# A change to a kernel

A Trainium2 kernel in raw Bass. Each change is traced through the code before it is run; then its result is given, and at the end why.

## The inputs

From the reference program:

~~~python
kernel_name = 'mk_adj_resnorm_d1_adj_r2_9131c3'
_drawn_inputs = setup_inputs
def setup_inputs(seed: int=0):
    np.random.seed(seed)
    _w = jnp.asarray
    def _rec_inputs():
        import jax
        import jax.numpy as jnp
        _gk = jax.random.key(seed)
        x = -0.0005963 + 1.001 * jax.random.normal(jax.random.fold_in(_gk, 1), (2048, 256), jnp.float32)
        _a = jax.random.bernoulli(jax.random.fold_in(_gk, 2), 0.00390625, (2048, 2048))
        _af = _a.astype(jnp.float32)
        adj = _af
        return (x, adj)
    x, adj = _rec_inputs()
    def _L0_gnn_setup():
        import jax, jax.numpy as jnp
        import numpy as np
        N = 3072
        D_IN = 256
        D_OUT = 256
        DENSITY = 0.005
        key = jax.random.key(seed)
        ks = jax.random.split(key, 12)
        x = jax.random.normal(ks[0], (N, D_IN), dtype=jnp.float32)
        adj_a = (jax.random.uniform(ks[1], (N, N)) < DENSITY).astype(jnp.float32)
        adj_b = (jax.random.uniform(ks[2], (N, N)) < DENSITY).astype(jnp.float32)
        W_sa = jax.random.normal(ks[3], (D_IN, D_OUT), dtype=jnp.float32) * (1.414 / np.sqrt(D_IN + D_OUT))
        a_sa = jax.random.normal(ks[4], (1, 2 * D_OUT), dtype=jnp.float32) * (1.414 / np.sqrt(1 + 2 * D_OUT))
        stdv = 1.0 / np.sqrt(D_OUT)
        W_gcnb = jax.random.uniform(ks[5], (D_IN, D_OUT), minval=-stdv, maxval=stdv, dtype=jnp.float32)
        b_gcnb = jax.random.uniform(ks[6], (D_OUT,), minval=-stdv, maxval=stdv, dtype=jnp.float32)
        s = 1.0 / np.sqrt(2 * D_IN)
        Wa = jax.random.uniform(ks[7], (1, 2 * D_IN), minval=-s, maxval=s, dtype=jnp.float32)
        ba = jax.random.uniform(ks[8], (1,), minval=-s, maxval=s, dtype=jnp.float32)
        Wb = jax.random.uniform(ks[9], (1, 2 * D_IN), minval=-s, maxval=s, dtype=jnp.float32)
        bb = jax.random.uniform(ks[10], (1,), minval=-s, maxval=s, dtype=jnp.float32)
        return {'x': x, 'adj_a': adj_a, 'adj_b': adj_b, 'W_sa': W_sa, 'a_sa': a_sa, 'W_gcnb': W_gcnb, 'b_gcnb': b_gcnb, 'Wa': Wa, 'ba': ba, 'Wb': Wb, 'bb': bb}
    _L0_gnn_all = _L0_gnn_setup()
    _L0_gnn_in = {k: v for k, v in _L0_gnn_all.items() if k in ('W_sa', 'a_sa', 'W_gcnb', 'b_gcnb', 'Wa', 'ba', 'Wb', 'bb')}
    del _L0_gnn_all
    return {'x': x, 'adj': adj, 'L0_gnn_W_sa': _L0_gnn_in['W_sa'], 'L0_gnn_a_sa': _L0_gnn_in['a_sa'], 'L0_gnn_W_gcnb': _L0_gnn_in['W_gcnb'], 'L0_gnn_b_gcnb': _L0_gnn_in['b_gcnb'], 'L0_gnn_Wa': _L0_gnn_in['Wa'], 'L0_gnn_ba': _L0_gnn_in['ba'], 'L0_gnn_Wb': _L0_gnn_in['Wb'], 'L0_gnn_bb': _L0_gnn_in['bb']}
def setup_inputs(seed=0):
    import zlib
    import numpy as np
    out = dict(_drawn_inputs(seed))
    spreads = {}
    factors = {'L0_gnn_a_sa': 2.762, 'L0_gnn_b_gcnb': 8.0, 'L0_gnn_Wa': 2.769}
    for name, (base, spread) in spreads.items():
        noise = np.random.default_rng([zlib.crc32(name.encode()), seed]).standard_normal(out[name].shape)
        drawn = base * np.exp(spread * noise) if base else spread * noise
        out[name] = jnp.asarray(drawn.astype(out[name].dtype))
    for name, factor in factors.items():
        out[name] = (out[name] * factor).astype(out[name].dtype)
    return out
~~~

## The kernel

This version passes the check below. Parts that the changes do not touch are left out, as marked.

~~~python
from contextlib import ExitStack
import concourse.bass as bass
from concourse import mybir
P = 128
F32 = mybir.dt.float32
BF16 = mybir.dt.bfloat16
FP16 = mybir.dt.float16
I32 = mybir.dt.int32
ALU = mybir.AluOpType
ACT = mybir.ActivationFunctionType
AX_X = mybir.AxisListType.X
SLOPE = 0.01
DEN_EPS = 1e-5
LN_EPS = 1e-5
EXP_ROOM = 80.0
ROW_SIZE = 8192.0
EXPONENT = 0x7F800000
CHUNK_BLOCKS = 2
GROUP = 4
def build(nc, x, adj, w_sa, a_sa, w_gcnb, b_gcnb, wa, ba, wb, bb, out):
    n, d = x.shape
    T = n // P
    KH = d // P
    CI = CHUNK_BLOCKS * P
    CHUNKS = n // CI
    GROUPS = T // GROUP
    RC = d + 4
    MC = d + 2
    FROM_G, FROM_H = 0, 1
    S_LEFT, S_RIGHT = d + 2, d + 3
    LOOP_PAIRS = (CHUNKS - 2) // 2
    MATS = 3
# ... lines 33 to 35 left out
    with ExitStack() as ctx:
        def sb(name, shape, dt):
            return ctx.enter_context(nc.sbuf_tensor(name, shape, dt))
        def sem(name):
            return ctx.enter_context(nc.semaphore(name))
        x_sb = sb("x_sb", [P, T, d], F32)
        adj_raw = sb("adj_raw", [P, 2, CHUNK_BLOCKS, n], F32)
# ... lines 43 to 49 left out
        xT = sb("xT", [P, 2, d], F32)
# ... lines 51 to 86 left out
        y_out = sb("y_out", [P, 2, d], F32)
        a_bc = y[:, :, :].rearrange("p b d -> p (b d)")
        a_prod = mix[:, 0, :]
        tp_bank = [ctx.enter_context(nc.psum_tensor(f"tp_bank{i}", [P, 512], F32)) for i in range(2)]
        sums = ctx.enter_context(nc.psum_tensor("sums", [P, 2 * MATS, 512], F32))
        acc = [sums[:, i, :] for i in range(2 * MATS)]
        proj_bank = [acc[1], acc[2]]
        adj0_bank, s_bank = acc[4], acc[5]
        w_loaded = sem("w_loaded")
        w_sa_loaded = sem("w_sa_loaded")
        a_loaded = sem("a_loaded")
        small_loaded = sem("small_loaded")
        x_loaded = [sem(f"x_loaded{g}") for g in range(GROUPS)]
        adj_loaded = [sem(f"adj_loaded{i}") for i in range(2)]
        consts_zeroed = sem("consts_zeroed")
# ... lines 102 to 108 left out
        xT_ready = sem("xT_ready")
# ... lines 110 to 120 left out
        s_row_ready = sem("s_row_ready")
        adjT_in_psum = sem("adjT_in_psum")
        a_ready = sem("a_ready")
        ac_ready = sem("ac_ready")
        b_ready = sem("b_ready")
        c_ready = sem("c_ready")
        a_sums_ready = sem("a_sums_ready")
        sums_ready = sem("sums_ready")
        sums_read = sem("sums_read")
# ... lines 130 to 143 left out
        rstd_ready = sem("rstd_ready")
        out_ready = sem("out_ready")
        out_stored = [sem(f"out_stored{b}") for b in range(2)]
        def adj_bf16(par, b, t):
            words = adj_raw[:, par, b, :].bitcast(BF16).rearrange("p (m two) -> p m two", two=2)
            return words[:, t * P:(t + 1) * P, 1]
        def is_first(c):
            return isinstance(c, int) and c == 0
        def tp_slot(bank, u):
            return bank[:, :].bitcast(BF16)[:, u * CI:(u + 1) * CI]
        block = ctx.enter_context(nc.Block())
        @block.sync
        def _(sp):
            def load_adj(c, par):
                for b in range(CHUNK_BLOCKS):
                    sp.dma_start(adj_raw[:, par, b, :], adj_v[bass.ds(c * CHUNK_BLOCKS + b, 1), :, :]
                                 .rearrange("q p m -> p (q m)")).then_inc(adj_loaded[par], 16)
            def store_chunk(c):
                for b in range(CHUNK_BLOCKS):
                    sp.wait_ge(out_ready, c * CHUNK_BLOCKS + b + 1)
                    sp.dma_start(out_v[bass.ds(c * CHUNK_BLOCKS + b, 1), :, :].rearrange("q p d -> p (q d)"),
                                 y_out[:, b, :]).then_inc(out_stored[b], 16)
            def step(c, par, load):
                if load:
                    sp.wait_ge(adjT_in_psum, (c + 2) * GROUPS)
                    load_adj(c + 3, 1 - par)
                store_chunk(c)
            def load_x(t0, t1, done):
                sp.dma_start(x_sb[:, t0:t1, :], x_v[:, t0:t1, :]).then_inc(done, 16)
            load_x(0, 1, row0_loaded)
            sp.dma_start(w_all[:, FROM_G, :, 0:d], w_gcnb.rearrange("(k p) n -> p k n", p=P)).then_inc(w_loaded, 16)
            sp.dma_start(w_all[:, FROM_H, :, 0:d], w_sa.rearrange("(k p) n -> p k n", p=P)).then_inc(w_sa_loaded, 16)
            sp.dma_start(a_bc, a_sa[0, :].partition_broadcast(P)).then_inc(a_loaded, 16)
            load_x(1, GROUP, x_loaded[0])
            for g in range(1, GROUPS):
                load_x(g * GROUP, (g + 1) * GROUP, x_loaded[g])
            load_adj(0, 0)
            load_adj(1, 1)
            sp.wait_ge(adjT_in_psum, GROUPS)
            load_adj(2, 0)
            with sp.Fori(0, (CHUNKS - 4) // 2) as k:
                for par in range(2):
                    step(2 * k + par, par, True)
            for c in range(CHUNKS - 4, CHUNKS):
                step(c, c % 2, c + 3 < CHUNKS)
            for b in range(CHUNK_BLOCKS):
                sp.wait_ge(out_stored[b], 16 * CHUNKS)
        @block.tensor
        def _(pe):
            pe.wait_ge(consts_ready, 2)
            def transpose_x(t):
                if t == 0:
                    pe.wait_ge(row0_loaded, 16)
                elif t % GROUP == 0 or t == 1:
                    pe.wait_ge(x_loaded[t // GROUP], 16)
                if t >= 2:
                    pe.wait_ge(xT_ready, t - 1)
                for k in range(KH):
                    mm = nc.tensor.transpose(tp_bank[t % 2][:, k * P:(k + 1) * P],
                                             x_sb[:, t, k * P:(k + 1) * P], ident_f[:, :])
                mm.then_inc(xT_in_psum, 1)
            def project(t):
                pe.wait_ge(xT_ready, t + 1)
                for part in (FROM_G, FROM_H):
                    if t:
                        pe.wait_ge(proj_ready, 2 * t - 1 + part)
                    for k in range(KH):
                        mm = nc.tensor.matmul(proj_bank[part][:, 0:RC], xT[:, t % 2, k * P:(k + 1) * P],
                                              w_all[:, part, k, :], start=(k == 0), stop=(k == KH - 1))
                    mm.then_inc(proj_in_psum, 1)
            def spread_s_left(t):
                if t % GROUP == 0 and t:
                    pe.wait_ge(s_row_ready, t // GROUP)
                for k in range(KH):
                    mm = nc.tensor.matmul(s_bank[:, (t % GROUP) * P:(t % GROUP + 1) * P], w_left[:, k, :],
                                          xT[:, t % 2, k * P:(k + 1) * P], start=(k == 0), stop=(k == KH - 1))
                mm.then_inc(s_row_in_psum, 1)
            def transpose_group(c, par, rnd, g, bank):
                if g == 0:
                    pe.wait_ge(adj_loaded[par], 16 * CHUNK_BLOCKS * rnd)
                for u in range(GROUP):
                    for b in range(CHUNK_BLOCKS):
                        mm = nc.tensor.transpose(tp_slot(bank, u)[:, b * P:(b + 1) * P],
                                                 adj_bf16(par, b, g * GROUP + u), ident_b[:, :])
                mm.then_inc(adjT_in_psum, 1)
            def products_a(g):
                pe.wait_ge(a_ready, g + 1)
                for t in range(g * GROUP, (g + 1) * GROUP):
                    pe.wait_ge(high_ready[0], t + 1)
                    pe.wait_ge(low_ready[0], t + 1)
                    for b in range(CHUNK_BLOCKS):
                        for half in range(2):
                            mm = nc.tensor.matmul(acc[b * MATS][:, 0:MC], left[:, 0, 0, t, b * P:(b + 1) * P],
                                                  right[:, 0, t, half, :], start=(t == 0 and half == 0),
                                                  stop=(t == T - 1 and half == 1))
                if g == GROUPS - 1:
                    mm.then_inc(a_sums_ready, CHUNK_BLOCKS)
            transpose_x(0)
            pe.wait_ge(w_loaded, 16 * 3)
            pe.wait_ge(pad_ready, 1)
            for t in range(T):
                if t + 1 < T:
                    transpose_x(t + 1)
                if t == 0:
                    pe.wait_ge(w_vecs_ready, 2 * KH)
                project(t)
                if t == 0:
                    pe.wait_ge(w_left_ready, KH)
                spread_s_left(t)
                if t % GROUP == 0 and t:
                    g = t // GROUP - 1
                    if g:
                        products_a(g - 1)
                        pe.wait_ge(ac_ready, g)
                    transpose_group(0, 0, 1, g, adj0_bank)
            pe.wait_ge(ac_ready, GROUPS - 1)
            transpose_group(0, 0, 1, GROUPS - 1, adj0_bank)
            products_a(GROUPS - 2)
            products_a(GROUPS - 1)
            def product(c, par, b, m, first):
                for t in range(T):
                    g = t // GROUP
                    if b == 0 and t % GROUP == 0:
                        pe.wait_ge((a_ready, b_ready, c_ready)[m], c * GROUPS + g + 1)
                    if first:
                        pe.wait_ge(high_ready[m], t + 1)
                        pe.wait_ge(low_ready[m], t + 1)
                    for half in range(2):
                        mm = nc.tensor.matmul(acc[b * MATS + m][:, 0:MC],
                                              left[:, par, m, t, b * P:(b + 1) * P],
                                              right[:, m, t, half, :],
                                              start=(t == 0 and half == 0), stop=(t == T - 1 and half == 1))
                if m == 0:
                    mm.then_inc(a_sums_ready, 1)
                if m == MATS - 1:
                    mm.then_inc(sums_ready, 1)
            def next_group(k, par, g):
                pe.wait_ge(ac_ready, (2 * k + par + 1) * GROUPS + g - 1)
                transpose_group(2 * k + par + 1, 1 - par, k + par + 1, g, tp_bank[g % 2])
            def step(k, par, nxt):
                c = 2 * k + par
                for b in range(CHUNK_BLOCKS):
                    for m in range(MATS):
                        if nxt and b * MATS + m < GROUPS:
                            next_group(k, par, b * MATS + m)
                        if m == 0:
                            pe.wait_ge(sums_read, c * CHUNK_BLOCKS + b - 1)
                        product(c, par, b, m, False)
            pe.wait_ge(proj_ready, 2 * T)
            pe.wait_ge(s_row_ready, GROUPS)
            next_group(0, 0, 0)
            next_group(0, 0, 1)
            for m in (1, 2):
                for b in range(CHUNK_BLOCKS):
                    product(0, 0, b, m, b == 0)
                    if m == 1:
                        next_group(0, 0, 2 + b)
            for m in range(MATS):
                for b in range(CHUNK_BLOCKS):
                    if m == 0:
                        pe.wait_ge(sums_read, b + 1)
                    product(1, 1, b, m, False)
                    if m * CHUNK_BLOCKS + b < GROUPS:
                        next_group(0, 1, m * CHUNK_BLOCKS + b)
            with pe.Fori(1, LOOP_PAIRS) as k:
                for par in range(2):
                    step(k, par, True)
            step(LOOP_PAIRS, 0, True)
            step(LOOP_PAIRS, 1, False)
        @block.scalar
        def _(act):
            for col, row in ((d, wa), (d + 1, wb)):
                act.dma_start(w_all[:, :, :, col:col + 1],
                              row.rearrange("a (s k p) -> p s k a", p=P, k=KH),
                              allow_slow_non_contiguous=True).then_inc(w_loaded, 16)
            act.dma_start(b_bc[:, :], b_gcnb.partition_broadcast(P)).then_inc(small_loaded, 16)
            act.dma_start(gate_b[:, 0:1], ba.partition_broadcast(P)).then_inc(small_loaded, 16)
            act.dma_start(gate_b[:, 1:2], bb.partition_broadcast(P)).then_inc(small_loaded, 16)
            def copy_xT(t):
                act.wait_ge(xT_in_psum, t + 1)
                if t >= 2:
                    act.wait_ge(s_row_in_psum, t - 1)
                nc.scalar.activation(xT[:, t % 2, :], tp_bank[t % 2][:, 0:d], ACT.Copy).then_inc(xT_ready, 1)
            def copy_proj(t):
                for part in (FROM_G, FROM_H):
                    act.wait_ge(proj_in_psum, 2 * t + part + 1)
                    nc.scalar.activation(proj[:, t, part, :], proj_bank[part][:, 0:RC],
                                         ACT.Copy).then_inc(proj_ready, 1)
            def exps(g):
                ts = slice(g * GROUP, (g + 1) * GROUP)
                act.wait_ge(clip_ready, g + 1)
                nc.scalar.activation(p_raw[:, ts], s_clip[:, ts, 1], ACT.Exp, scale=-1.0)
                nc.scalar.activation(p_top[:, ts], s_clip[:, ts, 1], ACT.Exp, scale=-1.0)
                nc.scalar.activation(q_raw[:, ts], proj[:, ts, FROM_H, S_RIGHT], ACT.Exp,
                                     scale=-SLOPE).then_inc(exps_ready, 1)
            def high_a(t):
                act.wait_ge(scale_a_ready, 1)
                nc.scalar.activation(right[:, 0, t, 0, :], proj[:, t, FROM_G, 0:MC], ACT.Copy,
                                     scale=scale[:, 0, t:t + 1]).then_inc(high_ready[0], 1)
            def copy_a(par, t, bank):
                return nc.scalar.activation(left[:, par, 0, t, :], tp_slot(bank, t % GROUP), ACT.Copy,
                                            scale=row_pow[:, t:t + 1])
            def copy_ac(par, t, bank):
                return nc.scalar.activation(left[:, par, 2, t, :], tp_slot(bank, t % GROUP), ACT.Copy,
                                            scale=left_c[:, t:t + 1])
            def copy_a_first(t):
                g = t // GROUP
                act.wait_ge(scale_a_ready, 2)
                act.wait_ge(scale_bc_ready, g + 1)
                act.wait_ge(adjT_in_psum, g + 1)
                a, ac = copy_a(0, t, adj0_bank), copy_ac(0, t, adj0_bank)
                if t % GROUP == GROUP - 1:
                    a.then_inc(a_ready, 1)
                    ac.then_inc(ac_ready, 1)
            def copy_s_row(g):
                act.wait_ge(s_row_in_psum, (g + 1) * GROUP)
                nc.scalar.activation(s_left_row[:, g * 512:(g + 1) * 512], s_bank, ACT.Copy).then_inc(s_row_ready, 1)
            def after(g, u):
                if u == 0:
                    exps(g)
                high_a(g * GROUP + u)
                if u > 0:
                    copy_a_first(g * GROUP + u - 1)
                if u == GROUP - 1:
                    copy_a_first(g * GROUP + u)
            copy_xT(0)
            for t in range(T):
                if t + 1 < T:
                    copy_xT(t + 1)
                copy_proj(t)
                if t % GROUP == GROUP - 1:
                    copy_s_row(t // GROUP)
                if t >= GROUP:
                    after(t // GROUP - 1, t % GROUP)
            for u in range(GROUP):
                after(GROUPS - 1, u)
            nc.scalar.activation(u_raw[:, 0, :], s_clip[:, :, 0], ACT.Exp, scale=-1.0)
            nc.scalar.activation(u_raw[:, 1, :], proj[:, :, FROM_H, S_LEFT], ACT.Exp, scale=-SLOPE).then_inc(u_ready, 1)
            def copy_group(c, par, g, recycled):
                if g == 0 and recycled:
                    act.wait_ge(sums_ready, (c - 1) * CHUNK_BLOCKS)
                act.wait_ge(adjT_in_psum, c * GROUPS + g + 1)
                for u in range(GROUP):
                    a = copy_a(par, g * GROUP + u, tp_bank[g % 2])
                a.then_inc(a_ready, 1)
                for u in range(GROUP):
                    ac = copy_ac(par, g * GROUP + u, tp_bank[g % 2])
                ac.then_inc(ac_ready, 1)
            def gate_ab(c, b):
                q = c * CHUNK_BLOCKS + b
                act.wait_ge(z_ready, q + 1)
                nc.scalar.activation(attn[:, b, :], z[:, b, :], ACT.Sigmoid).then_inc(attn_ready, 1)
                act.wait_ge(attn_ready, q + 1)
                nc.scalar.activation(xb[:, b, :], xb[:, b, :], ACT.Copy,
                                     scale=attn[:, b, 1:2]).then_inc(xb_gated_ready, 1)
            def squash(c, b):
                q = c * CHUNK_BLOCKS + b
                act.wait_ge(sums_read, q + 1)
                nc.scalar.activation(mix[:, b, :], mix[:, b, :], ACT.Sigmoid).then_inc(sig_ready, 1)
            def step(c, par, nxt, recycled=True):
                if nxt:
                    copy_group(c + 1, 1 - par, 0, recycled)
                gate_ab(c, 0)
                if nxt:
                    for g in range(1, GROUPS):
                        copy_group(c + 1, 1 - par, g, recycled)
                squash(c, 0)
                gate_ab(c, 1)
                squash(c, 1)
            for g in range(GROUPS):
                copy_group(1, 1, g, False)
            for b in range(CHUNK_BLOCKS):
                gate_ab(0, b)
            for b in range(CHUNK_BLOCKS):
                squash(0, b)
            for g in range(GROUPS):
                copy_group(2, 0, g, True)
            for b in range(CHUNK_BLOCKS):
                gate_ab(1, b)
            for b in range(CHUNK_BLOCKS):
                squash(1, b)
            with act.Fori(1, LOOP_PAIRS) as k:
                for par in range(2):
                    step(2 * k + par, par, True)
            step(CHUNKS - 2, 0, True)
            step(CHUNKS - 1, 1, False)
        @block.vector
        def _(dve):
# ... lines 432 to 450 left out
            nc.vector.tensor_reduce(w_max[:, 0:1], w_all[:, :, :, 0:d + 2].rearrange("p s k c -> p (s k) c"),
                                    mybir.AxisListType.XY, ALU.max, apply_absolute_value=True).then_inc(w_max_part, 1)
            steps = [0]
            def settled(op):
                steps[0] += 1
                op.then_inc(cols, 1)
                dve.wait_ge(cols, steps[0])
            dve.wait_ge(row0_loaded, 16)
            for g in range(GROUPS):
                dve.wait_ge(x_loaded[g], 16)
                op = nc.vector.tensor_reduce(x_max[:, g * GROUP:(g + 1) * GROUP],
                                             x_sb[:, g * GROUP:(g + 1) * GROUP, :], AX_X, ALU.max,
                                             apply_absolute_value=True)
            dve.wait_ge(w_max_ready, 1)
            settled(op)
            settled(nc.vector.tensor_scalar(row_bound[:, :], x_max[:, :], w_max[:, 1:2], float(d), ALU.mult, ALU.mult))
            settled(nc.vector.tensor_scalar(row_top[:, :], row_bound[:, :], 1.0, None, ALU.max))
            settled(nc.vector.tensor_scalar(row_inv[:, :].bitcast(I32), row_top[:, :].bitcast(I32),
                                            EXPONENT, EXPONENT, ALU.bitwise_and, ALU.bitwise_xor))
            nc.vector.tensor_scalar(scale[:, 0, :], row_inv[:, :], ROW_SIZE / 2, None,
                                    ALU.mult).then_inc(scale_a_ready, 1)
            nc.vector.tensor_scalar(row_pow[:, :].bitcast(I32), row_top[:, :].bitcast(I32), EXPONENT, None,
                                    ALU.bitwise_and).then_inc(scale_a_ready, 1)
            def columns(g):
                t0, t1 = g * GROUP, (g + 1) * GROUP
                dve.wait_ge(proj_ready, 2 * t1)
                nc.vector.tensor_scalar(s_clip[:, t0:t1, :], proj[:, t0:t1, FROM_H, S_LEFT:S_RIGHT + 1],
                                        -EXP_ROOM, EXP_ROOM, ALU.max, ALU.min).then_inc(clip_ready, 1)
                nc.vector.tensor_scalar(s_neg[:, t0:t1], proj[:, t0:t1, FROM_H, S_RIGHT], -1.0, None, ALU.mult)
                dve.wait_ge(scale_a_ready, 2)
                dve.wait_ge(exps_ready, g + 1)
                settled(nc.vector.reciprocal(p_rec[:, t0:t1], p_top[:, t0:t1]))
                settled(nc.vector.tensor_tensor(p_rest[:, t0:t1], p_raw[:, t0:t1], p_rec[:, t0:t1], ALU.mult))
                nc.vector.tensor_tensor(left_c[:, t0:t1], row_pow[:, t0:t1], p_top[:, t0:t1], ALU.mult)
                nc.vector.tensor_tensor(scale[:, 1, t0:t1], q_raw[:, t0:t1], scale[:, 0, t0:t1], ALU.mult)
                nc.vector.tensor_tensor(scale[:, 2, t0:t1], p_rest[:, t0:t1], scale[:, 0, t0:t1],
                                        ALU.mult).then_inc(scale_bc_ready, 1)
                dve.wait_ge(scale_bc_ready, g + 1)
                settled(nc.vector.tensor_copy(right[:, 1:3, t0:t1, 0, d], scale[:, 1:3, t0:t1]))
                nc.vector.tensor_tensor(right[:, 1:3, t0:t1, 1, d], scale[:, 1:3, t0:t1],
                                        right[:, 1:3, t0:t1, 0, d], ALU.subtract)
            def low(m, t):
                part, width = (FROM_G, MC) if m == 0 else (FROM_H, d)
                dve.wait_ge(high_ready[m], t + 1)
                nc.vector.scalar_tensor_tensor(out=right[:, m, t, 1, 0:width], in0=proj[:, t, part, 0:width],
                                               scalar=scale[:, m, t:t + 1], in1=right[:, m, t, 0, 0:width],
                                               op0=ALU.mult, op1=ALU.subtract).then_inc(low_ready[m], 1)
            def gate(m, c, par, g, recycled=True):
                if g == 0 and recycled:
                    dve.wait_ge(sums_ready, (c - 1) * CHUNK_BLOCKS)
                dve.wait_ge(a_ready if m == 1 else ac_ready, c * GROUPS + g + 1)
                s_row = s_left_row[:, bass.ds(c * CI, CI)]
                for u in range(GROUP):
                    t = g * GROUP + u
                    op = nc.vector.scalar_tensor_tensor(out=left[:, par, m, t, :], in0=s_row,
                                                        scalar=s_neg[:, t:t + 1],
                                                        in1=left[:, par, 0 if m == 1 else 2, t, :],
                                                        op0=ALU.is_lt if m == 1 else ALU.is_ge, op1=ALU.mult)
                op.then_inc(b_ready if m == 1 else c_ready, 1)
            def from_a(c, b):
                q = c * CHUNK_BLOCKS + b
                acc_a = acc[b * MATS]
                dve.wait_ge(a_sums_ready, q + 1)
                gate_q = gate_x[:, bass.ds(q, 1), :].rearrange("p q s -> p (q s)")
                nc.vector.scalar_tensor_tensor(out=z[:, b, :], in0=acc_a[:, d:d + 2], scalar=1.0 / ROW_SIZE,
                                               in1=gate_q, op0=ALU.mult, op1=ALU.add)
                nc.vector.scalar_tensor_tensor(out=xb[:, b, :], in0=acc_a[:, 0:d], scalar=1.0 / ROW_SIZE,
                                               in1=b_bc[:, :], op0=ALU.mult, op1=ALU.add).then_inc(z_ready, 1)
            def from_bc(c, b):
                q = c * CHUNK_BLOCKS + b
                acc_b, acc_c = acc[b * MATS + 1], acc[b * MATS + 2]
                dve.wait_ge(sums_ready, q + 1)
                uv_q = uv[:, bass.ds(q, 1), :].rearrange("p q s -> p (q s)")
                nc.vector.tensor_tensor(den_b[:, b, :], acc_b[:, d:d + 1], uv_q[:, 1:2],
                                        ALU.mult).then_inc(den_b_ready, 1)
                dve.wait_ge(den_b_ready, q + 1)
                nc.vector.scalar_tensor_tensor(out=den[:, b, :], in0=acc_c[:, d:d + 1], scalar=uv_q[:, 0:1],
                                               in1=den_b[:, b, :], op0=ALU.mult, op1=ALU.add).then_inc(den_ready, 1)
                dve.wait_ge(den_ready, 2 * q + 1)
                nc.vector.tensor_scalar(den[:, b, :], den[:, b, :], DEN_EPS, None, ALU.add).then_inc(den_ready, 1)
                dve.wait_ge(den_ready, 2 * q + 2)
                nc.vector.reciprocal(rden[:, b, :], den[:, b, :]).then_inc(rden_ready, 1)
                dve.wait_ge(rden_ready, q + 1)
                dve.wait_ge(attn_ready, q + 1)
                nc.vector.tensor_scalar(alpha[:, b, :], uv_q, rden[:, b, :], attn[:, b, 0:1], ALU.mult,
                                        ALU.mult).then_inc(alpha_ready, 1)
                dve.wait_ge(alpha_ready, q + 1)
                dve.wait_ge(xb_gated_ready, q + 1)
                nc.vector.scalar_tensor_tensor(out=mix[:, b, :], in0=acc_b[:, 0:d], scalar=alpha[:, b, 1:2],
                                               in1=xb[:, b, :], op0=ALU.mult,
                                               op1=ALU.add).then_inc(mix_b_ready, 1)
                dve.wait_ge(mix_b_ready, q + 1)
                nc.vector.scalar_tensor_tensor(out=mix[:, b, :], in0=acc_c[:, 0:d], scalar=alpha[:, b, 0:1],
                                               in1=mix[:, b, :], op0=ALU.mult, op1=ALU.add).then_inc(sums_read, 1)
            def statistics(c, b):
                q = c * CHUNK_BLOCKS + b
                dve.wait_ge(y_ready, q + 1)
                nc.vector.bn_stats(stats[:, b, :], y[:, b, :]).then_inc(stats_ready, 1)
                if b > 0 or not is_first(c):
                    normalise(c, 0) if b else normalise(c - 1, 1)
                else:
                    dve.wait_ge(stats_ready, q + 1)
                nc.vector.bn_aggr(mean_var[:, b, :], stats[:, b, :]).then_inc(mean_var_ready, 1)
                dve.wait_ge(mean_var_ready, q + 1)
                nc.vector.tensor_scalar(var_eps[:, b, :], mean_var[:, b, 1:2], LN_EPS, None,
                                        ALU.add).then_inc(var_eps_ready, 1)
            def normalise(c, b, more=True):
                q = c * CHUNK_BLOCKS + b
                if more:
                    dve.wait_ge(stats_ready, q + 2)
                dve.wait_ge(rstd_ready, q + 1)
                if not is_first(c):
                    dve.wait_ge(out_stored[b], 16 * c)
                nc.vector.tensor_scalar(y_out[:, b, :], y[:, b, :], mean_var[:, b, 0:1], rstd[:, b, :],
                                        ALU.subtract, ALU.mult).then_inc(out_ready, 1)
            def step(c, par, nxt):
                def gates(g):
                    if nxt:
                        gate(1, c + 1, 1 - par, g)
                        gate(2, c + 1, 1 - par, g)
                gates(0)
                statistics(c - 1, 1)
                from_a(c, 0)
                gates(1)
                gates(2)
                from_bc(c, 0)
                gates(3)
                statistics(c, 0)
                from_a(c, 1)
                from_bc(c, 1)
            def lows(m, g):
                for t in range(g * GROUP, (g + 1) * GROUP):
                    low(m, t)
            nc.vector.memset(right[:, 1:3, :, :, d + 1:d + 2], 0.0)
            columns(0)
            columns(1)
            for m in range(MATS):
                lows(m, 0)
            dve.wait_ge(s_row_ready, 1)
            gate(1, 0, 0, 0, recycled=False)
            gate(2, 0, 0, 0, recycled=False)
            columns(2)
            for m in range(MATS):
                lows(m, 1)
            gate(1, 0, 0, 1)
            gate(2, 0, 0, 1)
            columns(3)
            lows(0, 2)
            lows(0, 3)
            for m in (1, 2):
                for g in (2, 3):
                    lows(m, g)
                    gate(m, 0, 0, g)
            dve.wait_ge(u_ready, 1)
            dve.wait_ge(small_loaded, 16 * 3)
            nc.vector.tensor_scalar(uv[:, :, :], u_raw[:, :, :].rearrange("p s t -> p t s"), 1.0 / ROW_SIZE, None,
                                    ALU.mult).then_inc(cols, 1)
            for s in range(2):
                nc.vector.tensor_scalar(gate_x[:, :, s:s + 1], proj[:, :, FROM_H, d + s:d + s + 1],
                                        gate_b[:, s:s + 1], None, ALU.add).then_inc(cols, 1)
            dve.wait_ge(cols, steps[0] + 3)
            dve.wait_ge(s_row_ready, GROUPS)
            from_a(0, 0)
            from_a(0, 1)
            for g in range(GROUPS):
                gate(1, 1, 1, g, recycled=False)
            from_bc(0, 0)
            gate(2, 1, 1, 0)
            statistics(0, 0)
            from_bc(0, 1)
            for g in range(1, GROUPS):
                gate(2, 1, 1, g)
            statistics(0, 1)
            gate(1, 2, 0, 0)
            gate(2, 2, 0, 0)
            from_a(1, 0)
            from_a(1, 1)
            for g in range(1, GROUPS):
                gate(1, 2, 0, g)
                gate(2, 2, 0, g)
            from_bc(1, 0)
            statistics(1, 0)
            from_bc(1, 1)
            with dve.Fori(1, LOOP_PAIRS) as k:
                for par in range(2):
                    step(2 * k + par, par, True)
            step(CHUNKS - 2, 0, True)
            step(CHUNKS - 1, 1, False)
            statistics(CHUNKS - 1, 1)
            normalise(CHUNKS - 1, 1, more=False)
        @block.gpsimd
        def _(pool):
# ... lines 643 to 649 left out
            def high(m, t):
                nc.gpsimd.tensor_tensor(right[:, m, t, 0, 0:d], proj[:, t, FROM_H, 0:d],
                                        scale[:, m, t:t + 1].to_broadcast([P, d]), ALU.mult).then_inc(high_ready[m], 1)
# ... lines 653 to 655 left out
            for g in range(GROUPS):
                pool.wait_ge(scale_bc_ready, g + 1)
                for m in (1, 2):
                    for t in range(g * GROUP, (g + 1) * GROUP):
                        high(m, t)
            def finish(c, b, recycled):
                q = c * CHUNK_BLOCKS + b
                pool.wait_ge(sig_ready, q + 1)
                if recycled:
                    pool.wait_ge(out_ready, q - 1)
                nc.gpsimd.tensor_tensor(y[:, b, :], x_sb[:, bass.ds(q, 1), :].rearrange("p q d -> p (q d)"),
                                        mix[:, b, :], ALU.add).then_inc(y_ready, 1)
                pool.wait_ge(var_eps_ready, q + 1)
                nc.gpsimd.tensor_tensor(rstd[:, b, :], var_eps[:, b, :], minus_half[:, :],
                                        ALU.pow).then_inc(rstd_ready, 1)
# ... lines 671 to 675 left out
_INS = ["x", "adj", "L0_gnn_W_sa", "L0_gnn_a_sa", "L0_gnn_W_gcnb", "L0_gnn_b_gcnb",
        "L0_gnn_Wa", "L0_gnn_ba", "L0_gnn_Wb", "L0_gnn_bb"]
def kernel(**inputs):
# ... lines 679 to 684 left out
    for name in _INS:
        a = _np.ascontiguousarray(inputs[name])
        arrays[f"in_{name}_dram"] = a
        args.append(nc.dram_tensor(f"in_{name}_dram", a.shape, _mybir.dt.from_np(a.dtype), kind="ExternalInput").ap())
    o = nc.dram_tensor("out_dram", tuple(inputs["x"].shape), _mybir.dt.float32, kind="ExternalOutput").ap()
# ... lines 690 to 693 left out
~~~

## The check

Each version is built for the chip and then run in the instruction-level simulator with its race detector on. The run must end, and the outputs must be finite and agree with the reference within bounds. A version can fail by a data race, a semaphore race, a deadlock, NaN or inf, wrong values, a read of memory that it has not written, or a refusal by the build. The simulator fills memory that was never written with NaN and refuses most reads of bytes that still belong to an earlier tile.

## Change 1, to the kernel above

~~~diff
--- before.py
+++ after.py
@@ -90,8 +90,10 @@
         tp_bank = [ctx.enter_context(nc.psum_tensor(f"tp_bank{i}", [P, 512], F32)) for i in range(2)]
         sums = ctx.enter_context(nc.psum_tensor("sums", [P, 2 * MATS, 512], F32))
         acc = [sums[:, i, :] for i in range(2 * MATS)]
+        x_bank = tp_bank[0]
         proj_bank = [acc[1], acc[2]]
-        adj0_bank, s_bank = acc[4], acc[5]
+        first_bank = [acc[4], tp_bank[1]]
+        s_bank = acc[5]
         w_loaded = sem("w_loaded")
         w_sa_loaded = sem("w_sa_loaded")
         a_loaded = sem("a_loaded")
@@ -147,6 +149,11 @@
         def adj_bf16(par, b, t):
             words = adj_raw[:, par, b, :].bitcast(BF16).rearrange("p (m two) -> p m two", two=2)
             return words[:, t * P:(t + 1) * P, 1]
+        def group_count(c, g):
+            return 2 * g + c + 1 if isinstance(c, int) and c < 2 else c * GROUPS + g + 1
+        def gate_count(c, g):
+            turns = [(0, 0), (1, 0), (0, 1), (1, 1), (0, 2), (0, 3), (1, 2), (1, 3)]
+            return turns.index((c, g)) + 1 if isinstance(c, int) and c < 2 else c * GROUPS + g + 1
         def is_first(c):
             return isinstance(c, int) and c == 0
         def tp_slot(bank, u):
@@ -196,10 +203,10 @@
                     pe.wait_ge(row0_loaded, 16)
                 elif t % GROUP == 0 or t == 1:
                     pe.wait_ge(x_loaded[t // GROUP], 16)
-                if t >= 2:
-                    pe.wait_ge(xT_ready, t - 1)
+                if t:
+                    pe.wait_ge(xT_ready, t)
                 for k in range(KH):
-                    mm = nc.tensor.transpose(tp_bank[t % 2][:, k * P:(k + 1) * P],
+                    mm = nc.tensor.transpose(x_bank[:, k * P:(k + 1) * P],
                                              x_sb[:, t, k * P:(k + 1) * P], ident_f[:, :])
                 mm.then_inc(xT_in_psum, 1)
             def project(t):
@@ -227,7 +234,7 @@
                                                  adj_bf16(par, b, g * GROUP + u), ident_b[:, :])
                 mm.then_inc(adjT_in_psum, 1)
             def products_a(g):
-                pe.wait_ge(a_ready, g + 1)
+                pe.wait_ge(a_ready, group_count(0, g))
                 for t in range(g * GROUP, (g + 1) * GROUP):
                     pe.wait_ge(high_ready[0], t + 1)
                     pe.wait_ge(low_ready[0], t + 1)
@@ -238,6 +245,10 @@
                                                   stop=(t == T - 1 and half == 1))
                 if g == GROUPS - 1:
                     mm.then_inc(a_sums_ready, CHUNK_BLOCKS)
+            def first_group(c, g):
+                if g:
+                    pe.wait_ge(ac_ready, group_count(c, g - 1))
+                transpose_group(c, c, 1, g, first_bank[c])
             transpose_x(0)
             pe.wait_ge(w_loaded, 16 * 3)
             pe.wait_ge(pad_ready, 1)
@@ -250,21 +261,20 @@
                 if t == 0:
                     pe.wait_ge(w_left_ready, KH)
                 spread_s_left(t)
-                if t % GROUP == 0 and t:
-                    g = t // GROUP - 1
-                    if g:
-                        products_a(g - 1)
-                        pe.wait_ge(ac_ready, g)
-                    transpose_group(0, 0, 1, g, adj0_bank)
-            pe.wait_ge(ac_ready, GROUPS - 1)
-            transpose_group(0, 0, 1, GROUPS - 1, adj0_bank)
+                g = t // GROUP - 1
+                if g >= 0 and t % GROUP in (0, 2):
+                    first_group(t % GROUP // 2, g)
+                if g >= 1 and t % GROUP == 2:
+                    products_a(g - 1)
+            for c in range(2):
+                first_group(c, GROUPS - 1)
             products_a(GROUPS - 2)
             products_a(GROUPS - 1)
             def product(c, par, b, m, first):
                 for t in range(T):
                     g = t // GROUP
                     if b == 0 and t % GROUP == 0:
-                        pe.wait_ge((a_ready, b_ready, c_ready)[m], c * GROUPS + g + 1)
+                        pe.wait_ge((a_ready, b_ready, c_ready)[m], (gate_count if m else group_count)(c, g))
                     if first:
                         pe.wait_ge(high_ready[m], t + 1)
                         pe.wait_ge(low_ready[m], t + 1)
@@ -291,20 +301,10 @@
                         product(c, par, b, m, False)
             pe.wait_ge(proj_ready, 2 * T)
             pe.wait_ge(s_row_ready, GROUPS)
-            next_group(0, 0, 0)
-            next_group(0, 0, 1)
             for m in (1, 2):
                 for b in range(CHUNK_BLOCKS):
                     product(0, 0, b, m, b == 0)
-                    if m == 1:
-                        next_group(0, 0, 2 + b)
-            for m in range(MATS):
-                for b in range(CHUNK_BLOCKS):
-                    if m == 0:
-                        pe.wait_ge(sums_read, b + 1)
-                    product(1, 1, b, m, False)
-                    if m * CHUNK_BLOCKS + b < GROUPS:
-                        next_group(0, 1, m * CHUNK_BLOCKS + b)
+            step(0, 1, True)
             with pe.Fori(1, LOOP_PAIRS) as k:
                 for par in range(2):
                     step(k, par, True)
@@ -323,7 +323,7 @@
                 act.wait_ge(xT_in_psum, t + 1)
                 if t >= 2:
                     act.wait_ge(s_row_in_psum, t - 1)
-                nc.scalar.activation(xT[:, t % 2, :], tp_bank[t % 2][:, 0:d], ACT.Copy).then_inc(xT_ready, 1)
+                nc.scalar.activation(xT[:, t % 2, :], x_bank[:, 0:d], ACT.Copy).then_inc(xT_ready, 1)
             def copy_proj(t):
                 for part in (FROM_G, FROM_H):
                     act.wait_ge(proj_in_psum, 2 * t + part + 1)
@@ -346,12 +346,12 @@
             def copy_ac(par, t, bank):
                 return nc.scalar.activation(left[:, par, 2, t, :], tp_slot(bank, t % GROUP), ACT.Copy,
                                             scale=left_c[:, t:t + 1])
-            def copy_a_first(t):
+            def copy_first(c, t):
                 g = t // GROUP
                 act.wait_ge(scale_a_ready, 2)
                 act.wait_ge(scale_bc_ready, g + 1)
-                act.wait_ge(adjT_in_psum, g + 1)
-                a, ac = copy_a(0, t, adj0_bank), copy_ac(0, t, adj0_bank)
+                act.wait_ge(adjT_in_psum, group_count(c, g))
+                a, ac = copy_a(c, t, first_bank[c]), copy_ac(c, t, first_bank[c])
                 if t % GROUP == GROUP - 1:
                     a.then_inc(a_ready, 1)
                     ac.then_inc(ac_ready, 1)
@@ -359,13 +359,14 @@
                 act.wait_ge(s_row_in_psum, (g + 1) * GROUP)
                 nc.scalar.activation(s_left_row[:, g * 512:(g + 1) * 512], s_bank, ACT.Copy).then_inc(s_row_ready, 1)
             def after(g, u):
+                t0 = g * GROUP
                 if u == 0:
                     exps(g)
-                high_a(g * GROUP + u)
-                if u > 0:
-                    copy_a_first(g * GROUP + u - 1)
-                if u == GROUP - 1:
-                    copy_a_first(g * GROUP + u)
+                high_a(t0 + u)
+                first = {0: [(1, t0 - 2), (1, t0 - 1)] if g else [], 1: [(0, t0), (0, t0 + 1)],
+                         2: [(0, t0 + 2), (0, t0 + 3)], 3: [(1, t0), (1, t0 + 1)]}
+                for c, t in first[u]:
+                    copy_first(c, t)
             copy_xT(0)
             for t in range(T):
                 if t + 1 < T:
@@ -377,10 +378,12 @@
                     after(t // GROUP - 1, t % GROUP)
             for u in range(GROUP):
                 after(GROUPS - 1, u)
+            for t in (T - 2, T - 1):
+                copy_first(1, t)
             nc.scalar.activation(u_raw[:, 0, :], s_clip[:, :, 0], ACT.Exp, scale=-1.0)
             nc.scalar.activation(u_raw[:, 1, :], proj[:, :, FROM_H, S_LEFT], ACT.Exp, scale=-SLOPE).then_inc(u_ready, 1)
-            def copy_group(c, par, g, recycled):
-                if g == 0 and recycled:
+            def copy_group(c, par, g):
+                if g == 0:
                     act.wait_ge(sums_ready, (c - 1) * CHUNK_BLOCKS)
                 act.wait_ge(adjT_in_psum, c * GROUPS + g + 1)
                 for u in range(GROUP):
@@ -400,28 +403,21 @@
                 q = c * CHUNK_BLOCKS + b
                 act.wait_ge(sums_read, q + 1)
                 nc.scalar.activation(mix[:, b, :], mix[:, b, :], ACT.Sigmoid).then_inc(sig_ready, 1)
-            def step(c, par, nxt, recycled=True):
+            def step(c, par, nxt):
                 if nxt:
-                    copy_group(c + 1, 1 - par, 0, recycled)
+                    copy_group(c + 1, 1 - par, 0)
                 gate_ab(c, 0)
                 if nxt:
                     for g in range(1, GROUPS):
-                        copy_group(c + 1, 1 - par, g, recycled)
+                        copy_group(c + 1, 1 - par, g)
                 squash(c, 0)
                 gate_ab(c, 1)
                 squash(c, 1)
-            for g in range(GROUPS):
-                copy_group(1, 1, g, False)
             for b in range(CHUNK_BLOCKS):
                 gate_ab(0, b)
             for b in range(CHUNK_BLOCKS):
                 squash(0, b)
-            for g in range(GROUPS):
-                copy_group(2, 0, g, True)
-            for b in range(CHUNK_BLOCKS):
-                gate_ab(1, b)
-            for b in range(CHUNK_BLOCKS):
-                squash(1, b)
+            step(1, 1, True)
             with act.Fori(1, LOOP_PAIRS) as k:
                 for par in range(2):
                     step(2 * k + par, par, True)
@@ -471,12 +467,14 @@
                                     ALU.mult).then_inc(scale_a_ready, 1)
             nc.vector.tensor_scalar(row_pow[:, :].bitcast(I32), row_top[:, :].bitcast(I32), EXPONENT, None,
                                     ALU.bitwise_and).then_inc(scale_a_ready, 1)
-            def columns(g):
+            def scores(g):
                 t0, t1 = g * GROUP, (g + 1) * GROUP
                 dve.wait_ge(proj_ready, 2 * t1)
                 nc.vector.tensor_scalar(s_clip[:, t0:t1, :], proj[:, t0:t1, FROM_H, S_LEFT:S_RIGHT + 1],
                                         -EXP_ROOM, EXP_ROOM, ALU.max, ALU.min).then_inc(clip_ready, 1)
                 nc.vector.tensor_scalar(s_neg[:, t0:t1], proj[:, t0:t1, FROM_H, S_RIGHT], -1.0, None, ALU.mult)
+            def scales(g):
+                t0, t1 = g * GROUP, (g + 1) * GROUP
                 dve.wait_ge(scale_a_ready, 2)
                 dve.wait_ge(exps_ready, g + 1)
                 settled(nc.vector.reciprocal(p_rec[:, t0:t1], p_top[:, t0:t1]))
@@ -495,10 +493,10 @@
                 nc.vector.scalar_tensor_tensor(out=right[:, m, t, 1, 0:width], in0=proj[:, t, part, 0:width],
                                                scalar=scale[:, m, t:t + 1], in1=right[:, m, t, 0, 0:width],
                                                op0=ALU.mult, op1=ALU.subtract).then_inc(low_ready[m], 1)
-            def gate(m, c, par, g, recycled=True):
-                if g == 0 and recycled:
+            def gate(m, c, par, g):
+                if not (isinstance(c, int) and c < 2) and g == 0:
                     dve.wait_ge(sums_ready, (c - 1) * CHUNK_BLOCKS)
-                dve.wait_ge(a_ready if m == 1 else ac_ready, c * GROUPS + g + 1)
+                dve.wait_ge(a_ready if m == 1 else ac_ready, group_count(c, g))
                 s_row = s_left_row[:, bass.ds(c * CI, CI)]
                 for u in range(GROUP):
                     t = g * GROUP + u
@@ -582,23 +580,25 @@
                 for t in range(g * GROUP, (g + 1) * GROUP):
                     low(m, t)
             nc.vector.memset(right[:, 1:3, :, :, d + 1:d + 2], 0.0)
-            columns(0)
-            columns(1)
-            for m in range(MATS):
-                lows(m, 0)
-            dve.wait_ge(s_row_ready, 1)
-            gate(1, 0, 0, 0, recycled=False)
-            gate(2, 0, 0, 0, recycled=False)
-            columns(2)
-            for m in range(MATS):
-                lows(m, 1)
-            gate(1, 0, 0, 1)
-            gate(2, 0, 0, 1)
-            columns(3)
-            lows(0, 2)
-            lows(0, 3)
+            scores(0)
+            scales(0)
+            for g in range(1, GROUPS - 1):
+                scores(g)
+                lows(0, g - 1)
+                scales(g)
+                lows(1, g - 1)
+                lows(2, g - 1)
+                if g == 1:
+                    dve.wait_ge(s_row_ready, 1)
+                for c in range(2):
+                    gate(1, c, c, g - 1)
+                    gate(2, c, c, g - 1)
+            scores(GROUPS - 1)
+            lows(0, GROUPS - 2)
+            scales(GROUPS - 1)
+            lows(0, GROUPS - 1)
             for m in (1, 2):
-                for g in (2, 3):
+                for g in (GROUPS - 2, GROUPS - 1):
                     lows(m, g)
                     gate(m, 0, 0, g)
             dve.wait_ge(u_ready, 1)
@@ -612,25 +612,13 @@
             dve.wait_ge(s_row_ready, GROUPS)
             from_a(0, 0)
             from_a(0, 1)
-            for g in range(GROUPS):
-                gate(1, 1, 1, g, recycled=False)
+            for m in (1, 2):
+                for g in (GROUPS - 2, GROUPS - 1):
+                    gate(m, 1, 1, g)
             from_bc(0, 0)
-            gate(2, 1, 1, 0)
             statistics(0, 0)
             from_bc(0, 1)
-            for g in range(1, GROUPS):
-                gate(2, 1, 1, g)
-            statistics(0, 1)
-            gate(1, 2, 0, 0)
-            gate(2, 2, 0, 0)
-            from_a(1, 0)
-            from_a(1, 1)
-            for g in range(1, GROUPS):
-                gate(1, 2, 0, g)
-                gate(2, 2, 0, g)
-            from_bc(1, 0)
-            statistics(1, 0)
-            from_bc(1, 1)
+            step(1, 1, True)
             with dve.Fori(1, LOOP_PAIRS) as k:
                 for par in range(2):
                     step(2 * k + par, par, True)
~~~

### Trace

1. Hunks in order.
   - Names: `x_bank = tp_bank[0]`, `first_bank = [acc[4], tp_bank[1]]`, `s_bank = acc[5]`.
   - `group_count` and `gate_count`: expected values of adjT_in_psum/a_ready/ac_ready and b_ready/c_ready for chunks 0 and 1.
   - `transpose_x`: one bank, wait `xT_ready >= t`.
   - `products_a`, `first_group`, the PE prologue loop: chunks 0 and 1 transposed alternately.
   - `product` waits; the PE tail becomes `step(0, 1, True)`.
   - ACT: `copy_xT`, `copy_first`, `after`, `copy_group`, `step(1, 1, True)`.
   - DVE: `columns` split into `scores`/`scales`, `gate` waits, new gate order, `step(1, 1, True)`.
   - The `@block.sync` body appears in no hunk.

2. Constants: T=16, GROUPS=4, CHUNKS=8, CI=256, LOOP_PAIRS=3. PE calls `first_group` at t=4 (0,0), t=6 (1,0), t=8 (0,1), t=10 (1,1), t=12 (0,2), t=14 (1,2), then (0,3), (1,3). Each adds 1 to adjT_in_psum, so (c,g) finishes at 2g+c+1, which is `group_count`. Chunk 2 then continues at 9, matching `c * GROUPS + g + 1`.

3. Does the single x bank hold? `transpose_x(t)` waits `xT_ready >= t`, meaning copy_xT(t-1) has read the bank. ACT issues copy_xT(t+1) before copy_proj(t), and PE issues transpose_x(t+1) before project(t). Neither waits on the other in a ring. Sound, and tp_bank[1] is free for chunk 1.

4. Does ACT produce in the same order? `after(g,1)` and `after(g,2)` copy all four tiles of (0,g). `after(g,3)` plus `after(g+1,0)` copy (1,g), and the tail copies (1, 14..15). a_ready therefore counts (0,0),(1,0),(0,1)... as `group_count` says. The DVE order of gates is (0,0),(1,0),(0,1),(1,1), then per m (0,2),(0,3), later (1,2),(1,3); this is `turns`.

5. Does the prologue stall? PE t=8 waits ac_ready 1, posted at ACT t=6. PE t=10 waits 2, posted at ACT t=8 in after(1,0), whose exps(1) needs scores(1), which needs proj_ready 16 from ACT t=7. products_a(0) needs lows(0,0), traced after scores(1). PE t=12 waits 3 (ACT t=10); t=14 waits 4 (ACT t=12), with exps(2) behind scores(2), behind gates needing a_ready 2. After the loop, (0,3) waits 5 (ACT t=14) and (1,3) waits 6 (after(3,0)); scores(3) comes behind gates needing a_ready 4. after(3,1) needs scales(3), which precedes lows(0,3). No cycle appears.

6. Bank reuse after the removed `next_group(0,0,1)`, which carried `ac_ready >= 4`. product(0,0,1,1) writes acc[4], which copy_ac(0,15) reads. Its b_ready wait counts a gate that itself waits only for a_ready 7. However products_a(3) already waited `high_ready[0] >= 16`, posted by high_a(15) in after(3,3), behind both copies of after(3,2) on ACT; the Trainium skill's PSUM page calls that queue strict FIFO. That closes it. acc[5] is covered by `s_row_ready >= GROUPS`.

7. tp_bank[1] in step(0,1): next_group(0,1,1) waits `ac_ready >= 8`, so (1,3) has been copied out. next_group(0,1,0) waits 7 and uses tp_bank[0], whose last reader was copy_xT(15). next_group(0,1,2) waits 9, posted by copy_group(2,0,0), which waits sums_ready 2 and adjT_in_psum 9. sums_read waits are 1 and 2. Consistent.

8. Now adj_raw, which PE reads through `adj_bf16(par, b, g * GROUP + u)`. Chunk 0 sits in par 0, chunk 1 in par 1. SP still runs `sp.wait_ge(adjT_in_psum, GROUPS)` and then `load_adj(2, 0)`, which writes `adj_raw[:, 0, b, :]` whole for both b. What does a count of 4 mean now? By step 2 it is reached after (0,0),(1,0),(0,1),(1,1). Chunk 0's groups 2 and 3 reach 5 and 7; formerly count 4 was chunk 0's fourth group.

9. Does anything else hold that DMA back? SP's earlier instructions are load issues without waits; the only gate is the value 4. Does PE wait for anything that orders (0,2) and (0,3) before it? first_group(0,2) at t=12 waits ac_ready 3, and transpose_group waits adj_loaded only when `g == 0`. So PE reads columns 1024..2047 of par 0, while SP's DMA for chunk 2 writes the same bytes, with no semaphore between them. The DMA is released at PE t=10; the reads come at t=12 and after the loop, the latter behind exps(2) and exps(3) chains. The overlap is two read groups against a 2 MiB load.

10. Is par 1 hit too? `step(0)` on SP waits `adjT_in_psum >= 8` before load_adj(3, 1), and 8 is all of both chunks. That is closed. adj_loaded[0] going from 32 to 64 does not confuse a wait, since (0,0) passed its 32 before the count reached 4.

11. Other places: step(1,1,True) on DVE calls statistics(0,1), from_a(1,0), from_bc(1,0), statistics(1,0), from_a(1,1), from_bc(1,1), the sequence ACT and PE expect. Operands are the old kinds in the old memories, and the build has nothing new to refuse. Lines 671 to 675 of the pool are left out and nothing rests on them.

12. Weighing: counts, banks and progress hold. The unordered write of adj_raw par 0 against the transposes of chunk 0 groups 2 and 3 exists on every schedule. If the DMA lands early the values would be wrong as well, but the race detector meets the unordered accesses first. The forecast is a data race on adj_raw.

Verdict before the run: it fails with a data race (chance of passing: 3 in 100).

### Result

The version failed with a data race.

~~~text
RaceCondition: Single-core race (core 0)
READ(adj_raw) without proper synchronization with prior op WRITE(adj_raw) that updates adj_loaded0 to 48, but this READ only waited on adj_loaded0 >= 32. The prior op is SDMA packets on HWDGE queue of SP (qSPDynamicHW) engines 0,1,2,3,4,5,6,7,8,9,10,11,12,13,14,15 (#12 on engine 0).
Prior Instruction I-65 :  SP DMACopy wait:S[adjT_in_psum]>=4 out=[dt.float32@adj_raw_set:[[8192, 128], [1, 2048]]] in=[dt.float32@in_adj_dram_set+1048576:[[2048, 128], [1, 2048]]] queue=qSPDynamicHW mode=Copy oob_is_err=True cce_op=AluOpType.bypass single_packet=False ant_dge_precooked=True  update:S[adj_loaded0]+=16
Current Instruction I-408 :  PE Matmult wait:S[ac_ready]>=3 out=[dt.bfloat16@sums_set+4096:[[6144, 128], [1, 128]]] in=[dt.bfloat16@ident_b_set:[[128, 128], [1, 128]], dt.bfloat16@adj_raw_set+2049:[[16384, 128], [2, 128]]] start_tensor_calc=True stop_tensor_calc=True is_transpose=True tile_size=(128, 128) tile_position=(0, 0) 
~~~

## Trying a fix

Steps 8 and 9 found it. I-65 is `load_adj(2, 0)`, released by adjT_in_psum>=4 and raising adj_loaded0 to 48; I-408, waiting ac_ready>=3, is the first transpose of `first_group(0, 2)`. The SP wait needs chunk 0's last group, count 7; later SP waits hold.

~~~diff
--- before.py
+++ after.py
@@ -187,5 +187,5 @@
             load_adj(0, 0)
             load_adj(1, 1)
-            sp.wait_ge(adjT_in_psum, GROUPS)
+            sp.wait_ge(adjT_in_psum, group_count(0, GROUPS - 1))
             load_adj(2, 0)
             with sp.Fori(0, (CHUNKS - 4) // 2) as k:
~~~

Count 7 follows every PE read of chunk 0 in adj_raw, so the reload comes after them, and PE passed its adj_loaded wait of 32 long before. None of the seven groups needs chunk 2, so no ring of waits forms; the next SP wait is 8, for parity 1. The remaining risk is a fault in the reordered prologue or in `step(0, 1, True)` that the first race hid; the counts and bank reuse recounted there agree. Chance of passing: 90 in 100.

The patched version passed the check.

The pass confirms that a count of 7 orders the refill after the transposes of chunk 0 and that no second fault shows in the simulator; the patched version was not run on a chip. The patch cures the fault with the one wait needed. It gives up only the early release: the load of chunk 2 now starts three group transposes later in PE's order. The interleaving stays whole.

## Why change 1 failed

A wait that frees a buffer for a refill must pass only after the buffer's last read, either by counting it or by counting something ordered after it. The Trainium skill's architecture page calls unsynchronised access to the same memory a real hazard, so on a chip chunk 2's values could enter chunk 0's transposes. Before the change only chunk 0's four groups had counted by 4, which made `sp.wait_ge(adjT_in_psum, GROUPS)` exact.

The trace in hindsight. The verdict and its cause were right. Step 8 decided it by asking what count 4 means after the interleaving; step 9 showed that no other wait orders the load.

A false clause, step 9: the later read is "behind exps(2) and exps(3) chains". (0,3) waits `ac_ready` 5, posted in `after(2, 2)`, so exps(2) gates it; exps(3), in `after(3, 0)`, precedes value 6, which gates (1,3). The finding does not rest on it.

Step 6 gives `product(0, 0, 1, 1)` a `b_ready` wait of its own; `product` waits only when `b == 0`, so that wait belongs to `product(0, 0, 0, 1)`, issued before it on PE. The step's conclusion stands.

Step 11 says that nothing rests on lines 671 to 675. The race does not, but `statistics` waits for `y_ready`, which only `finish` raises, and the calls of `finish` stand in those lines. That `step(1, 1, True)` makes progress therefore rests on them too; the pass of the patched version bears it out in the simulator.

The patched version's pass agrees with steps 3 to 7 and 10 on the bank reuse, the counts and the absence of deadlock in the simulator.

To carry over. When a change reorders or interleaves the increments of one counting semaphore, recompute the meaning of every wait on it, including those on an engine absent from the diff, and above all a wait that frees a buffer for a DMA refill.
